# Raw-semaphore GNN plus top-2 MoE kernel: layer-norm statistics buffering and handshakes of the second GNN layer reworked

A Trainium2 kernel in raw Bass, reviewed for correctness before it was run.

## The reference

~~~python
import numpy as np
import jax
import jax.numpy as jnp
def _softmax(x, axis=-1):
    return jax.nn.softmax(x, axis=axis)
def _gelu(x):
    return jax.nn.gelu(x, approximate=True)
def _silu(x):
    return jax.nn.silu(x)
def _sigmoid(x):
    return jax.nn.sigmoid(x)
def _layernorm(x, axis=-1, eps=1e-05):
    m = jnp.mean(x, axis=axis, keepdims=True)
    v = jnp.var(x, axis=axis, keepdims=True)
    return (x - m) / jnp.sqrt(v + eps)
def _scatter_add(tgt, idx, src, axis=0):
    return tgt.at[idx].add(src)
def _segment_sum(src, seg, n):
    return jax.ops.segment_sum(src, seg, n)
kernel_name = 'mk_adj_ffn_d1_adj_r2_a4f6fe'
def setup_inputs(seed: int=0):
    np.random.seed(seed)
    _w = jnp.asarray
    def _rec_inputs():
        import jax
        import jax.numpy as jnp
        _gk = jax.random.key(seed)
        x = -0.0003929 + 0.9999 * jax.random.normal(jax.random.fold_in(_gk, 1), (32, 256, 128), jnp.float32)
        _w = (1.0 + jnp.arange(256, dtype=jnp.float32)) ** (-0.5)
        _w = _w / _w.mean()
        _pij = jnp.clip(0.015625 * _w[:, None] * _w[None, :], 0.0, 1.0)
        _a = jax.random.uniform(jax.random.fold_in(_gk, 2), (256, 256)) < _pij
        _a = jnp.logical_or(_a, jnp.swapaxes(_a, -1, -2))
        _a = jnp.logical_or(_a, jnp.eye(256, dtype=bool))
        _af = _a.astype(jnp.float32)
        _af = _af * jax.random.uniform(jax.random.fold_in(_gk, 3), (256, 256), jnp.float32, 0.05, 1)
        adj = _af
        return (x, adj)
    x, adj = _rec_inputs()
    def _L0_gnn_setup():
        import jax, jax.numpy as jnp
        import numpy as np
        EPS = 1e-05
        def _batchnorm(x, gamma, beta):
            mu = jnp.mean(x, axis=0)
            var = jnp.var(x, axis=0)
            return (x - mu) * jax.lax.rsqrt(var + EPS) * gamma + beta
        key = jax.random.key(seed)
        ks = jax.random.split(key, 4)
        b, n, d, h, o = (32, 1024, 128, 256, 128)
        features = jax.random.normal(ks[0], (b, n, d), dtype=jnp.float32)
        A = jax.random.uniform(ks[1], (n, n), dtype=jnp.float32)
        lim1 = float(np.sqrt(6.0 / (d + h)))
        W1 = jax.random.uniform(ks[2], (h, d), minval=-lim1, maxval=lim1, dtype=jnp.float32)
        b1 = jnp.zeros((h,), jnp.float32)
        lim2 = float(np.sqrt(6.0 / (h + o)))
        W2 = jax.random.uniform(ks[3], (o, h), minval=-lim2, maxval=lim2, dtype=jnp.float32)
        b2 = jnp.zeros((o,), jnp.float32)
        g1 = jnp.ones((h,), jnp.float32)
        be1 = jnp.zeros((h,), jnp.float32)
        g2 = jnp.ones((o,), jnp.float32)
        be2 = jnp.zeros((o,), jnp.float32)
        return {'features': features, 'A': A, 'W1': W1, 'b1': b1, 'g1': g1, 'be1': be1, 'W2': W2, 'b2': b2, 'g2': g2, 'be2': be2}
    _L0_gnn_all = _L0_gnn_setup()
    _L0_gnn_in = {k: v for k, v in _L0_gnn_all.items() if k in ('W1', 'b1', 'g1', 'be1', 'W2', 'b2', 'g2', 'be2')}
    del _L0_gnn_all
    def _L0_ffn_setup():
        import jax, jax.numpy as jnp
        import numpy as np
        B, S, D, E, H, K = (4, 2048, 128, 8, 256, 2)
        key = jax.random.key(seed)
        ks = jax.random.split(key, 6)
        x = jax.random.normal(ks[0], (B, S, D), jnp.float32)
        Wg = jax.random.normal(ks[1], (D, E), jnp.float32) * 0.02
        bg = jnp.zeros((E,), jnp.float32)
        W1 = jax.random.normal(ks[2], (E, D, H), jnp.float32) * 0.02
        b1 = jnp.zeros((E, H), jnp.float32)
        W2 = jax.random.normal(ks[3], (E, H, D), jnp.float32) * 0.02
        b2 = jnp.zeros((E, D), jnp.float32)
        return {'x': x, 'Wg': Wg, 'bg': bg, 'W1': W1, 'b1': b1, 'W2': W2, 'b2': b2}
    _L0_ffn_all = _L0_ffn_setup()
    _L0_ffn_in = {k: v for k, v in _L0_ffn_all.items() if k in ('Wg', 'bg', 'W1', 'b1', 'W2', 'b2')}
    del _L0_ffn_all
    return {'x': x, 'adj': adj, 'L0_gnn_W1': _L0_gnn_in['W1'], 'L0_gnn_b1': _L0_gnn_in['b1'], 'L0_gnn_g1': _L0_gnn_in['g1'], 'L0_gnn_be1': _L0_gnn_in['be1'], 'L0_gnn_W2': _L0_gnn_in['W2'], 'L0_gnn_b2': _L0_gnn_in['b2'], 'L0_gnn_g2': _L0_gnn_in['g2'], 'L0_gnn_be2': _L0_gnn_in['be2'], 'L0_ffn_Wg': _L0_ffn_in['Wg'], 'L0_ffn_bg': _L0_ffn_in['bg'], 'L0_ffn_W1': _L0_ffn_in['W1'], 'L0_ffn_b1': _L0_ffn_in['b1'], 'L0_ffn_W2': _L0_ffn_in['W2'], 'L0_ffn_b2': _L0_ffn_in['b2']}
def reference(x, adj, L0_gnn_W1, L0_gnn_b1, L0_gnn_g1, L0_gnn_be1, L0_gnn_W2, L0_gnn_b2, L0_gnn_g2, L0_gnn_be2, L0_ffn_Wg, L0_ffn_bg, L0_ffn_W1, L0_ffn_b1, L0_ffn_W2, L0_ffn_b2):
    import jax
    import jax.numpy as jnp
    def _L0_gnn_ref(features, A, W1, b1, g1, be1, W2, b2, g2, be2):
        import jax, jax.numpy as jnp
        import numpy as np
        EPS = 1e-05
        def _batchnorm(x, gamma, beta):
            mu = jnp.mean(x, axis=0)
            var = jnp.var(x, axis=0)
            return (x - mu) * jax.lax.rsqrt(var + EPS) * gamma + beta
        b, n, d = features.shape
        A_norm = A + jnp.eye(n, dtype=A.dtype)
        deg = jnp.sum(A_norm, axis=0) + jnp.sum(A_norm, axis=1) - jnp.diagonal(A_norm)
        dinv = jax.lax.rsqrt(deg)
        A_hat = A_norm * dinv[:, None] * dinv[None, :]
        agg = jnp.einsum('nm,bmd->bnd', A_hat, features)
        x = agg.reshape(-1, d)
        h = jax.nn.relu(_batchnorm(x @ W1.T + b1, g1, be1))
        out = h @ W2.T + b2
        out = _batchnorm(out, g2, be2)
        return out.reshape(b, n, -1)
    def _L0_ffn_ref(x, Wg, bg, W1, b1, W2, b2):
        import jax, jax.numpy as jnp
        import numpy as np
        B, S, D, E, H, K = (4, 2048, 128, 8, 256, 2)
        Bv, Sv, Dv = x.shape
        gate_scores = x @ Wg + bg
        _, idx = jax.lax.top_k(gate_scores, K)
        mask = jax.nn.one_hot(idx, E, dtype=x.dtype).sum(axis=-2)
        xf = x.reshape(-1, Dv)
        mf = mask.reshape(-1, E)
        h = jax.nn.gelu(jnp.einsum('td,edh->teh', xf, W1) + b1[None], approximate=False)
        y = jnp.einsum('teh,ehd->ted', h, W2) + b2[None]
        out = jnp.einsum('ted,te->td', y, mf)
        return out.reshape(Bv, Sv, Dv)
    x = x + _L0_gnn_ref(_layernorm(x, axis=-1), adj, L0_gnn_W1, L0_gnn_b1, L0_gnn_g1, L0_gnn_be1, L0_gnn_W2, L0_gnn_b2, L0_gnn_g2, L0_gnn_be2)
    x = x + _L0_ffn_ref(_layernorm(x, axis=-1), L0_ffn_Wg, L0_ffn_bg, L0_ffn_W1, L0_ffn_b1, L0_ffn_W2, L0_ffn_b2)
    return x
_drawn_inputs = setup_inputs
def setup_inputs(seed=0):
    import zlib
    import numpy as np
    out = dict(_drawn_inputs(seed))
    spreads = {'L0_gnn_b1': (0.0, 0.8),
     'L0_gnn_g1': (1.0, 0.2),
     'L0_gnn_be1': (0.0, 0.1),
     'L0_gnn_b2': (0.0, 0.8),
     'L0_gnn_g2': (1.0, 0.2),
     'L0_gnn_be2': (0.0, 0.1),
     'L0_ffn_bg': (0.0, 0.1),
     'L0_ffn_b1': (0.0, 0.489),
     'L0_ffn_b2': (0.0, 0.1)}
    factors = {}
    for name, (base, spread) in spreads.items():
        noise = np.random.default_rng([zlib.crc32(name.encode()), seed]).standard_normal(out[name].shape)
        drawn = base * np.exp(spread * noise) if base else spread * noise
        out[name] = jnp.asarray(drawn.astype(out[name].dtype))
    for name, factor in factors.items():
        out[name] = (out[name] * factor).astype(out[name].dtype)
    return out
~~~

## The kernel before

This version failed with a data race:

~~~text
RaceCondition: Single-core race (core 0)
WRITE(x_stats) without proper synchronization with prior op READ(x_stats) which is DVE instruction #25, but this WRITE is only synchronized with DVE instructions through #24.
Prior Instruction I-1191 : DVE BNStatsAggregate wait:S[ln_stats_step]>=2 out=[dt.float32@x_mv_set+8:[[16, 128], [1, 2]]] in=[dt.float32@x_stats_set:[[24, 128], [1, 6]]] 
Current Instruction I-1202 : DVE BNStats wait:S[x_loaded]>=3 out=[dt.float32@x_stats_set:[[24, 128], [1, 6]]] in=[dt.float32@x_sb_set+1024:[[8192, 128], [1, 128]]] 
~~~

~~~python
from contextlib import ExitStack
from itertools import count
import concourse.bass as bass
from concourse import mybir
F32 = mybir.dt.float32
F32R = mybir.dt.float32r
BF16 = mybir.dt.bfloat16
U32 = mybir.dt.uint32
ALU = mybir.AluOpType
ACT = mybir.ActivationFunctionType
AX_X = mybir.AxisListType.X
P = 128
EPS = 1e-5
def wait(engine, semaphore, value):
    if isinstance(value, int) and value <= 0:
        return
    engine.wait_ge(semaphore, value)
def gnn_moe_program(nc, x, adj, gw1, gb1, gg1, gbe1, gw2, gb2, gg2, gbe2, wg, bg, fw1, fb1, fw2, fb2, out):
    B, N, D = x.shape
    H = gw1.shape[0]
    E, _, FH = fw1.shape
    KT = N // P
    HT = H // P
    FT = FH // P
    BG = 2
    G = B // BG
    T = BG * N
    J = T // P
    PAIRS = G // 2
    LOADS = 8
    assert D == P and KT == 2 and HT == 2 and FT == 2 and T == 512 and G % LOADS == 0
    x_rows = x.rearrange("b (p k) d -> p b (k d)", k=KT)
    out_rows = out.rearrange("b (p k) d -> p b (k d)", k=KT)
    with ExitStack() as ctx:
        def sb(name, shape, dt):
            return ctx.enter_context(nc.sbuf_tensor(name, shape, dt))
        def sem(name):
            return ctx.enter_context(nc.semaphore(name))
        x_sb = sb("x_sb", [P, G * J, D], F32)
        h1 = sb("h1", [P, HT, G * T], F32)
        y = h1[:, 0, :]
        spare = h1[:, 1, :]
        ident = sb("ident", [P, P], F32)
        ident_bf = sb("ident_bf", [P, P], BF16)
        ones = sb("ones", [P, 2], F32)
        minus_half = sb("minus_half", [P, J], F32)
        expert_number = sb("expert_number", [P, J, E], F32)
        zero_col = sb("zero_col", [P, 1], F32)
        adj_sb = sb("adj_sb", [P, KT, N], F32)
        eye = sb("eye", [P, KT, N], F32)
        eye_adj = sb("eye_adj", [P, KT, N], F32)
        a_t = sb("a_t", [P, KT, N], F32)
        row_sum = sb("row_sum", [P, KT], F32)
        diag = sb("diag", [P, KT], F32)
        deg = sb("deg", [P, KT], F32)
        dinv = sb("dinv", [P, KT], F32)
        NV = 3 * HT + 3 + E * FT + E
        vec_rows = sb("vec_rows", [P, P], F32)
        vec = sb("vec", [P, P], F32)
        names, at = {}, 0
        for name, rows in (("gb1", HT), ("gg1", HT), ("gbe1", HT), ("gb2", 1), ("gg2", 1), ("gbe2", 1),
                            ("fb1", E * FT), ("fb2", E)):
            names[name] = at
            at += rows
        assert at == NV
        def column(name, k=0):
            return vec[:, names[name] + k:names[name] + k + 1]
        gw1_raw = sb("gw1_raw", [P, HT, D], F32)
        gw2_raw = sb("gw2_raw", [P, H], F32)
        gw_t = sb("gw_t", [P, 2 * HT, P], F32)
        bg_sb = sb("bg_sb", [P, E], F32)
        wg_raw = sb("wg_raw", [P, E], F32)
        wg_hi = sb("wg_hi", [P, E], F32R)
        wg_lo = sb("wg_lo", [P, E], F32R)
        W1C = E * FH
        W2C = E * FT * D
        fw_raw = sb("fw_raw", [P, W1C + W2C], F32)
        fw_hi = sb("fw_hi", [P, W1C + W2C], F32R)
        fw_lo = sb("fw_lo", [P, W1C + W2C], F32R)
        mask_bc = fw_raw[:].bitcast(BF16)[:, 0:2 * E * T].rearrange("p (u e t) -> p u e t", u=2, e=E)
        def w1(part, e, f):
            return part[:, e * FH + f * P:e * FH + (f + 1) * P]
        def w2(part, e, f):
            at = W1C + (e * FT + f) * D
            return part[:, at:at + D]
        phase_buf = sb("phase_buf", [P, 4 * T], F32)
        xln = phase_buf[:, 0:2 * T].rearrange("p (u j d) -> p u j d", u=2, j=J)
        agg_t = phase_buf[:, 2 * T:4 * T].rearrange("p (u t) -> p u t", u=2)
        h_relu = phase_buf[:, :].rearrange("p (u k t) -> p u k t", u=2, k=HT)
        x_stats = sb("x_stats", [P, J, 6], F32)
        x_mv = sb("x_mv", [P, 2, J, 2], F32)
        x_var = sb("x_var", [P, 2, J], F32)
        x_rstd = sb("x_rstd", [P, 2, J], F32)
        h_stats = sb("h_stats", [P, HT, G, 6], F32)
        h_mv = sb("h_mv", [P, HT, 2], F32)
        y_stats = sb("y_stats", [P, G, 6], F32)
        y_mv = sb("y_mv", [P, 2], F32)
        bn_var = sb("bn_var", [P, HT + 1], F32)
        bn_rstd = sb("bn_rstd", [P, HT + 1], F32)
        bn_scale = sb("bn_scale", [P, HT + 1], F32)
        bn_shift = sb("bn_shift", [P, HT + 1], F32)
        bn_mean_scaled = sb("bn_mean_scaled", [P, HT + 1], F32)
        at = 0
        def carve(count):
            nonlocal at
            at += count
            assert at <= G * T
            return spare[:, at - count:at]
        y_norm = carve(T)
        x_norm = carve(T).rearrange("p (j d) -> p j d", j=J)
        hid = carve(2 * FT * T).rearrange("p (r f t) -> p r f t", r=2, f=FT)
        y_masked = carve(2 * T).rearrange("p (r t) -> p r t", r=2)
        ffn_sum = carve(2 * T).rearrange("p (u t) -> p u t", u=2)
        out_sb = carve(2 * T).rearrange("p (u j d) -> p u j d", u=2, j=J)
        xt_hi = sb("xt_hi", [P, 2, T], F32R)
        xt_lo = sb("xt_lo", [P, 2, T], F32R)
        hid_hi = sb("hid_hi", [P, 2, FT, T], F32R)
        hid_lo = sb("hid_lo", [P, 2, FT, T], F32R)
        gate = sb("gate", [P, J, E], F32)
        gate_max = sb("gate_max", [P, J, 8], F32)
        gate_idx = sb("gate_idx", [P, J, 8], U32)
        picked = sb("picked", [P, 2, J, E], F32)
        mask = sb("mask", [P, E, J], BF16)
        mask_t = sb("mask_t", [E * J, P], BF16)
        mask_dram = nc.dram_tensor("mask_dram", (2, E * J, P), BF16).ap()
        psum = ctx.enter_context(nc.psum_tensor("psum", [P, 8, T], F32))
        agg_ps = psum[:, 0:2, :]
        h1_ps = psum[:, 2:6, :].rearrange("p (u k) t -> p u k t", u=2)
        y_ps = psum[:, 6:8, :]
        hid_ps = psum[:, 0:4, :].rearrange("p (r f) t -> p r f t", r=2)
        ffn_ps = psum[:, 4:6, :]
        work_a = psum[:, 6, :]
        work_b = psum[:, 7, :]
        const_ready = sem("const_ready")
        adj_loaded = sem("adj_loaded")
        vec_zeroed = sem("vec_zeroed")
        vec_loaded = sem("vec_loaded")
        gw_loaded = sem("gw_loaded")
        fw_loaded = sem("fw_loaded")
        x_load = [sem(f"x_load{i}") for i in range(LOADS)]
        x_loaded = sem("x_loaded")
        adj_step = sem("adj_step")
        deg_ready = sem("deg_ready")
        dinv_ready = sem("dinv_ready")
        col_sum_done = sem("col_sum_done")
        adj_scaled = sem("adj_scaled")
        adj_turned = sem("adj_turned")
        a_t_ready = sem("a_t_ready")
        weights_turned = sem("weights_turned")
        weights_ready = sem("weights_ready")
        wg_split = sem("wg_split")
        fw_split = sem("fw_split")
        ln_stats_step = sem("ln_stats_step")
        ln_mv_ready = sem("ln_mv_ready")
        ln_var_step = sem("ln_var_step")
        ln_rstd_ready = sem("ln_rstd_ready")
        xln_ready = sem("xln_ready")
        agg_done = sem("agg_done")
        agg_copied = sem("agg_copied")
        h1_done = sem("h1_done")
        h1_ready = sem("h1_ready")
        h1_counted = sem("h1_counted")
        bn_mv_ready = sem("bn_mv_ready")
        bn_var_step = sem("bn_var_step")
        bn_rstd_ready = sem("bn_rstd_ready")
        bn_step = sem("bn_step")
        bn_ready = sem("bn_ready")
        relu_done = sem("relu_done")
        y_done = sem("y_done")
        y_ready = sem("y_ready")
        y_counted = sem("y_counted")
        y_normed = sem("y_normed")
        y_turned = sem("y_turned")
        x2_ready = sem("x2_ready")
        x_normed = sem("x_normed")
        xt_done = sem("xt_done")
        xt_hi_ready = sem("xt_hi_ready")
        xt_lo_ready = sem("xt_lo_ready")
        gate_done = sem("gate_done")
        gate_step = sem("gate_step")
        mask_ready = sem("mask_ready")
        mask_turned = sem("mask_turned")
        mask_t_ready = sem("mask_t_ready")
        mask_stored = sem("mask_stored")
        mask_loaded = [sem(f"mask_loaded{u}") for u in range(2)]
        up_done = sem("up_done")
        gelu_done = sem("gelu_done")
        hi_done = sem("hi_done")
        lo_done = sem("lo_done")
        down_done = sem("down_done")
        masked = sem("masked")
        added = sem("added")
        sum_turned = sem("sum_turned")
        out_ready = sem("out_ready")
        out_stored = [sem(f"out_stored{u}") for u in range(2)]
        block = ctx.enter_context(nc.Block())
        register_numbers = count()
        def wait_apart(engine, semaphore, value):
            if not isinstance(value, int):
                with engine.register(f"wait_value{next(register_numbers)}") as register:
                    engine.reg_mov(register, value)
                    engine.wait_ge(vec_zeroed, 1)
                    engine.wait_ge(semaphore, register)
                return
            engine.wait_ge(vec_zeroed, 1)
            wait(engine, semaphore, value)
        def group_tiles(g):
            return x_sb[:, bass.ds(g * J, J), :]
        def group_columns(buf, g):
            return buf[:, bass.ds(g * T, T)]
        @block.sync
        def _(sp):
            sp.dma_start(adj_sb[:], adj.rearrange("(p k) m -> p k m", k=KT)).then_inc(adj_loaded, 16)
            per = B // LOADS
            def load_x(i):
                sp.dma_start(x_sb[:, i * per * KT:(i + 1) * per * KT, :].rearrange("p (b k) d -> p b (k d)", k=KT),
                             x_rows[:, i * per:(i + 1) * per, :]).then_inc(x_load[i], 16)
            load_x(0)
            wait(sp, vec_zeroed, 1)
            for name, source in (("gb1", gb1), ("gg1", gg1), ("gbe1", gbe1), ("gb2", gb2), ("gg2", gg2), ("gbe2", gbe2)):
                rows = source.shape[0] // P
                sp.dma_start(vec_rows[names[name]:names[name] + rows, :],
                             source.rearrange("(k p) -> k p", p=P)).then_inc(vec_loaded, 16)
            sp.dma_start(vec_rows[names["fb1"]:names["fb1"] + E * FT, :],
                         fb1.rearrange("e (f p) -> (e f) p", p=P)).then_inc(vec_loaded, 16)
            sp.dma_start(vec_rows[names["fb2"]:names["fb2"] + E, :], fb2).then_inc(vec_loaded, 16)
            sp.dma_start(gw1_raw[:], gw1.rearrange("(k p) d -> p k d", p=P)).then_inc(gw_loaded, 16)
            sp.dma_start(gw2_raw[:], gw2).then_inc(gw_loaded, 16)
            for i in range(1, LOADS):
                load_x(i)
            sp.dma_start(wg_raw[:], wg).then_inc(fw_loaded, 16)
            sp.dma_start(bg_sb[:], bg.unsqueeze(0).to_broadcast([P, E])).then_inc(fw_loaded, 16)
            sp.dma_start(fw_raw[:, 0:W1C].rearrange("p (e h) -> p e h", e=E),
                         fw1.rearrange("e d h -> d e h")).then_inc(fw_loaded, 16)
            sp.dma_start(fw_raw[:, W1C:W1C + W2C].rearrange("p (e f d) -> p e f d", e=E, f=FT),
                         fw2.rearrange("e (f p) d -> p e f d", p=P)).then_inc(fw_loaded, 16)
            for i in range(LOADS):
                wait(sp, x_load[i], 16)
                sp.sem_inc(x_loaded, G // LOADS)
            def spread_mask(g, i, u):
                wait(sp, mask_t_ready, g + 1)
                sp.dma_start(mask_dram[u], mask_t[:]).then_inc(mask_stored, 16)
                wait_apart(sp, mask_stored, g * 16 + 16)
                wait(sp, masked, (g - 1) * E)
                sp.dma_start(mask_bc[:, u].rearrange("p e t -> p (e t)"),
                             mask_dram[u].rearrange("r q -> (r q)").unsqueeze(0).to_broadcast([P, E * T])
                             ).then_inc(mask_loaded[u], 16)
            def store_out(g, u):
                wait_apart(sp, out_ready, g + 1)
                sp.dma_start(out_rows[:, bass.ds(g * BG, BG), :],
                             out_sb[:, u].rearrange("p (b k) d -> p b (k d)", k=KT)).then_inc(out_stored[u], 16)
            wait(sp, fw_split, 4)
            spread_mask(0, 0, 0)
            def turn(i, first=False, last=False):
                for u in range(2):
                    g = i * 2 + u
                    if not (first and u == 0):
                        store_out(g - 1, 1 - u)
                    if not (last and u == 1):
                        spread_mask(g + 1, i, 1 - u)
            turn(0, first=True)
            with sp.Fori(1, PAIRS - 1) as i:
                turn(i)
            turn(PAIRS - 1, last=True)
            store_out(G - 1, 1)
            for u in range(2):
                wait(sp, out_stored[u], PAIRS * 16)
        @block.gpsimd
        def _(pool):
            steps = 0
            def const(ins):
                nonlocal steps
                steps += 1
                ins.then_inc(const_ready, 1)
            pool.memset(vec_rows[:], 0.0).then_inc(vec_zeroed, 1)
            const(pool.memset(eye[:], 0.0))
            const(pool.memset(ident[:], 0.0))
            wait(pool, const_ready, steps)
            for k in range(KT):
                const(pool.affine_select(out=eye[:, k, :], in_=eye[:, k, :], compare_op=ALU.not_equal, fill=1.0,
                                         base=k, pattern=[[-1, N]], channel_multiplier=KT))
            const(pool.affine_select(out=ident[:], in_=ident[:], compare_op=ALU.not_equal, fill=1.0,
                                     base=0, pattern=[[-1, P]], channel_multiplier=1))
            const(pool.memset(ones[:], 1.0))
            const(pool.memset(minus_half[:], -0.5))
            for e in range(E):
                const(pool.memset(expert_number[:, :, e], float(e)))
            wait(pool, const_ready, steps)
            const(pool.tensor_copy(ident_bf[:], ident[:]))
            wait(pool, const_ready, steps)
            wait(pool, deg_ready, 1)
            pool.tensor_tensor(dinv[:], deg[:], minus_half[:, 0:KT], ALU.pow).then_inc(dinv_ready, 1)
            def layer_norm_rstd(n, u):
                wait_apart(pool, ln_mv_ready, n + 1)
                pool.tensor_scalar(x_var[:, u], x_mv[:, u, :, 1], EPS, None, ALU.add).then_inc(ln_var_step, 1)
                wait(pool, ln_var_step, n + 1)
                pool.tensor_tensor(x_rstd[:, u], x_var[:, u], minus_half[:], ALU.pow).then_inc(ln_rstd_ready, 1)
            def batch_norm_rstd(at, mean_var, count, done):
                wait(pool, bn_mv_ready, done)
                pool.tensor_scalar(bn_var[:, at:at + count], mean_var, EPS, None, ALU.add).then_inc(bn_var_step, 1)
                wait(pool, bn_var_step, done)
                pool.tensor_tensor(bn_rstd[:, at:at + count], bn_var[:, at:at + count], minus_half[:, 0:count],
                                   ALU.pow).then_inc(bn_rstd_ready, 1)
            with pool.Fori(0, PAIRS) as i:
                for u in range(2):
                    layer_norm_rstd(i * 2 + u, u)
            batch_norm_rstd(0, h_mv[:, :, 1], HT, 1)
            wait(pool, fw_loaded, 64)
            for a, b in ((0, W1C), (W1C, W1C + W2C)):
                pool.tensor_copy(fw_hi[:, a:b], fw_raw[:, a:b]).then_inc(fw_split, 1)
            wait(pool, fw_split, 2)
            for a, b in ((0, W1C), (W1C, W1C + W2C)):
                pool.tensor_tensor(fw_lo[:, a:b], fw_raw[:, a:b], fw_hi[:, a:b].bitcast(F32),
                                   ALU.subtract).then_inc(fw_split, 1)
            batch_norm_rstd(HT, y_mv[:, 1:2], 1, 2)
            layer_norm_rstd(G, 0)
            def turn(i, last=False):
                for u in range(2):
                    g = i * 2 + u
                    for e in range(E):
                        if e == 2 and not (last and u == 1):
                            layer_norm_rstd(g + 1 + G, 1 - u)
                        if e >= 1:
                            wait(pool, masked, g * E + e + 1)
                            wait(pool, added, g * (E - 1) + e - 1)
                            pool.tensor_tensor(ffn_sum[:, u], ffn_sum[:, u], y_masked[:, e % 2],
                                               ALU.add).then_inc(added, 1)
            turn(0)
            with pool.Fori(1, PAIRS - 1) as i:
                turn(i)
            turn(PAIRS - 1, last=True)
        @block.scalar
        def _(act):
            def evacuate_hidden(g, u):
                wait(act, h1_done, g + 1)
                for k in range(HT):
                    act.activation(group_columns(h1[:, k, :], g), h1_ps[:, u, k, :], ACT.Identity,
                                   bias=column("gb1", k)).then_inc(h1_ready, 1)
            def evacuate_aggregate(g, u):
                wait(act, agg_done, g + 1)
                act.copy(agg_t[:, u], agg_ps[:, u]).then_inc(agg_copied, 1)
            wait(act, weights_ready, 2)
            evacuate_aggregate(0, 0)
            evacuate_aggregate(1, 1)
            evacuate_hidden(0, 0)
            with act.Fori(0, PAIRS - 1) as i:
                for u in range(2):
                    evacuate_aggregate(i * 2 + 2 + u, u)
                    evacuate_hidden(i * 2 + 1 + u, 1 - u)
            evacuate_hidden(G - 1, 1)
            wait(act, bn_ready, 1)
            with act.Fori(0, PAIRS) as i:
                for u in range(2):
                    g = i * 2 + u
                    wait(act, y_done, g + 1)
                    for k in range(HT):
                        act.activation(h_relu[:, u, k, :], group_columns(h1[:, k, :], g), ACT.Relu,
                                       bias=bn_shift[:, k:k + 1], scale=bn_scale[:, k:k + 1]).then_inc(relu_done, 1)
            def split_hi_x(n, u):
                wait(act, xt_done, n + 1)
                act.copy(xt_hi[:, u], work_b).then_inc(xt_hi_ready, 1)
            split_hi_x(0, 0)
            def turn(i, last=False):
                for u in range(2):
                    g = i * 2 + u
                    for e in range(E):
                        q = g * E + e
                        r = e % 2
                        for f in range(FT):
                            wait(act, up_done, q * FT + f + 1)
                            if f == 0:
                                wait(act, lo_done, q - 1)
                            act.activation(hid[:, r, f, :], hid_ps[:, r, f, :], ACT.Gelu,
                                           bias=column("fb1", e * FT + f)).then_inc(gelu_done, 1)
                        wait(act, gelu_done, (q + 1) * FT)
                        wait(act, down_done, q - 1)
                        act.copy(hid_hi[:, r], hid[:, r]).then_inc(hi_done, 1)
                        if e == 4 and not (last and u == 1):
                            split_hi_x(g + 1, 1 - u)
            turn(0)
            with act.Fori(1, PAIRS - 1) as i:
                turn(i)
            turn(PAIRS - 1, last=True)
        @block.vector
        def _(dve):
            wait(dve, const_ready, 5)
            wait(dve, adj_loaded, 16)
            dve.tensor_tensor(adj_sb[:], adj_sb[:], eye[:], ALU.add).then_inc(adj_step, 1)
            wait(dve, adj_step, 1)
            dve.tensor_reduce(row_sum[:], adj_sb[:], AX_X, ALU.add).then_inc(adj_step, 1)
            dve.tensor_tensor(eye_adj[:], adj_sb[:], eye[:], ALU.mult).then_inc(adj_step, 1)
            wait(dve, adj_step, 3)
            dve.tensor_reduce(diag[:], eye_adj[:], AX_X, ALU.add).then_inc(adj_step, 1)
            wait(dve, col_sum_done, 1)
            dve.tensor_tensor(deg[:], work_a[:, 0:KT], row_sum[:], ALU.add).then_inc(adj_step, 1)
            wait(dve, adj_step, 5)
            dve.tensor_tensor(deg[:], deg[:], diag[:], ALU.subtract).then_inc(deg_ready, 1)
            wait(dve, weights_turned, 1)
            dve.tensor_copy(vec[:], h1_ps[:, 0, 0, 0:P]).then_inc(weights_ready, 1)
            wait(dve, weights_turned, 2)
            dve.tensor_copy(gw_t[:], h1_ps[:, 0, 1, :].rearrange("p (c q) -> p c q", q=P)).then_inc(weights_ready, 1)
            def layer_norm_stats(g, n, u):
                tiles = group_tiles(g)
                for j in range(J):
                    ins = dve.bn_stats(x_stats[:, j, :], tiles[:, j, :])
                ins.then_inc(ln_stats_step, 1)
                wait_apart(dve, ln_stats_step, n + 1)
                for j in range(J):
                    ins = dve.bn_aggr(x_mv[:, u, j, :], x_stats[:, j, :])
                ins.then_inc(ln_mv_ready, 1)
            def layer_norm_apply(target, g, n, u, ready):
                wait(dve, ln_rstd_ready, n + 1)
                tiles = group_tiles(g)
                for j in range(J):
                    ins = dve.tensor_scalar(target[:, j, :], tiles[:, j, :], x_mv[:, u, j, 0:1],
                                            x_rstd[:, u, j:j + 1], ALU.subtract, ALU.mult)
                ins.then_inc(ready, 1)
            def hidden_stats(g):
                wait_apart(dve, h1_ready, g * HT + HT)
                for k in range(HT):
                    ins = dve.bn_stats(h_stats[:, k, bass.ds(g, 1), :].rearrange("p a s -> p (a s)"),
                                       group_columns(h1[:, k, :], g))
                ins.then_inc(h1_counted, 1)
            wait(dve, x_loaded, 1)
            layer_norm_stats(0, 0, 0)
            wait(dve, dinv_ready, 1)
            for k in range(KT):
                dve.tensor_scalar(adj_sb[:, k, :], adj_sb[:, k, :], dinv[:, k:k + 1], None,
                                  ALU.mult).then_inc(adj_scaled, 1)
            wait(dve, adj_turned, 1)
            for k in range(KT):
                dve.tensor_scalar(a_t[:, k, :], work_b[:, k * N:(k + 1) * N], dinv[:, k:k + 1], None,
                                  ALU.mult).then_inc(a_t_ready, 1)
            def gnn_turn(i, first=False, last=False):
                for u in range(2):
                    g = i * 2 + u
                    if not (last and u == 1):
                        wait_apart(dve, x_loaded, g + 2)
                        layer_norm_stats(g + 1, g + 1, 1 - u)
                    wait(dve, agg_done, g - 1)
                    layer_norm_apply(xln[:, u], g, g, u, xln_ready)
                    if not (first and u == 0):
                        hidden_stats(g - 1)
            gnn_turn(0, first=True)
            with dve.Fori(1, PAIRS - 1) as i:
                gnn_turn(i)
            gnn_turn(PAIRS - 1, last=True)
            hidden_stats(G - 1)
            def batch_norm(at, count, mean, gamma, beta, done):
                wait(dve, bn_rstd_ready, done)
                c = slice(at, at + count)
                dve.tensor_tensor(bn_scale[:, c], bn_rstd[:, c], gamma, ALU.mult).then_inc(bn_step, 1)
                wait(dve, bn_step, 2 * done - 1)
                dve.tensor_tensor(bn_mean_scaled[:, c], mean, bn_scale[:, c], ALU.mult).then_inc(bn_step, 1)
                wait(dve, bn_step, 2 * done)
                dve.tensor_tensor(bn_shift[:, c], beta, bn_mean_scaled[:, c], ALU.subtract).then_inc(bn_ready, 1)
            wait(dve, h1_counted, G)
            for k in range(HT):
                ins = dve.bn_aggr(h_mv[:, k, :], h_stats[:, k].rearrange("p g s -> p (g s)"))
            ins.then_inc(bn_mv_ready, 1)
            batch_norm(0, HT, h_mv[:, :, 0], vec[:, names["gg1"]:names["gg1"] + HT],
                       vec[:, names["gbe1"]:names["gbe1"] + HT], 1)
            wait(dve, fw_loaded, 64)
            dve.tensor_copy(wg_hi[:], wg_raw[:]).then_inc(wg_split, 1)
            wait(dve, wg_split, 1)
            dve.tensor_tensor(wg_lo[:], wg_raw[:], wg_hi[:].bitcast(F32), ALU.subtract).then_inc(wg_split, 1)
            with dve.Fori(0, PAIRS) as i:
                for u in range(2):
                    g = i * 2 + u
                    wait(dve, y_done, g + 3)
                    dve.tensor_scalar(group_columns(y, g), y_ps[:, u], column("gb2"), None,
                                      ALU.add).then_inc(y_ready, 1)
                    wait_apart(dve, y_ready, g + 1)
                    dve.bn_stats(y_stats[:, bass.ds(g, 1), :].rearrange("p a s -> p (a s)"),
                                 group_columns(y, g)).then_inc(y_counted, 1)
            wait(dve, y_counted, G)
            dve.bn_aggr(y_mv[:], y_stats[:].rearrange("p g s -> p (g s)")).then_inc(bn_mv_ready, 1)
            batch_norm(HT, 1, y_mv[:, 0:1], column("gg2"), column("gbe2"), 2)
            wait(dve, bn_ready, 2)
            def norm_y(n):
                wait(dve, y_turned, n)
                dve.tensor_scalar(y_norm, group_columns(y, n), bn_scale[:, HT:HT + 1], bn_shift[:, HT:HT + 1],
                                  ALU.mult, ALU.add).then_inc(y_normed, 1)
            def add_residual(n, u):
                wait(dve, y_turned, n + 1)
                tiles = group_tiles(n)
                dve.tensor_tensor(tiles, work_a.rearrange("p (j d) -> p j d", j=J), tiles, ALU.add).then_inc(x2_ready, 1)
                wait_apart(dve, x2_ready, n + 1)
                layer_norm_stats(n, n + G, u)
            def norm_x(n, u):
                wait(dve, xt_done, n)
                layer_norm_apply(x_norm, n, n + G, u, x_normed)
            def split_lo_x(n, u):
                wait(dve, xt_hi_ready, n + 1)
                dve.tensor_tensor(xt_lo[:, u], work_b, xt_hi[:, u].bitcast(F32), ALU.subtract).then_inc(xt_lo_ready, 1)
            def pick_experts(n):
                wait(dve, gate_done, n + 1)
                bias = bg_sb[:].unsqueeze(1).to_broadcast([P, J, E])
                dve.tensor_tensor(gate[:], work_a[:, 0:J * E].rearrange("p (j e) -> p j e", j=J), bias,
                                  ALU.add).then_inc(gate_step, 1)
                wait_apart(dve, gate_step, n * 4 + 1)
                for j in range(J):
                    ins = dve.max(gate_max[:, j, :], gate[:, j, :])
                ins.then_inc(gate_step, 1)
                wait_apart(dve, gate_step, n * 4 + 2)
                for j in range(J):
                    ins = dve.max_index(gate_idx[:, j, :], gate_max[:, j, :], gate[:, j, :])
                ins.then_inc(gate_step, 1)
                wait(dve, gate_step, n * 4 + 3)
                for k in range(2):
                    ins = dve.tensor_tensor(picked[:, k], expert_number[:],
                                            gate_idx[:, :, k:k + 1].to_broadcast([P, J, E]), ALU.is_equal)
                ins.then_inc(gate_step, 1)
                wait(dve, gate_step, n * 4 + 4)
                wait(dve, mask_turned, n)
                dve.tensor_tensor(mask[:].rearrange("p e j -> p j e"), picked[:, 0], picked[:, 1],
                                  ALU.add).then_inc(mask_ready, 1)
            def copy_mask(n):
                wait(dve, mask_turned, n + 1)
                wait(dve, mask_stored, n * 16)
                dve.tensor_copy(mask_t[:], work_b[0:E * J, 0:P]).then_inc(mask_t_ready, 1)
            def mask_expert(g, e, i, u):
                q = g * E + e
                wait(dve, down_done, q + 1)
                if e == 0:
                    wait(dve, mask_loaded[u], i * 16 + 16)
                    wait(dve, sum_turned, g - 1)
                    target = ffn_sum[:, u]
                else:
                    wait(dve, added, g * (E - 1) + (e - 2 if e > 2 else 0))
                    target = y_masked[:, e % 2]
                dve.scalar_tensor_tensor(out=target, in0=ffn_ps[:, e % 2], scalar=column("fb2", e),
                                         in1=mask_bc[:, u, e, :], op0=ALU.add, op1=ALU.mult).then_inc(masked, 1)
            def split_lo_hidden(g, e):
                q = g * E + e
                wait(dve, hi_done, q + 1)
                wait(dve, down_done, q - 1)
                dve.tensor_tensor(hid_lo[:, e % 2], hid[:, e % 2], hid_hi[:, e % 2].bitcast(F32),
                                  ALU.subtract).then_inc(lo_done, 1)
            def finish(o, i, u):
                wait(dve, sum_turned, o + 1)
                wait(dve, out_stored[u], i * 16)
                dve.tensor_tensor(out_sb[:, u], work_b.rearrange("p (j d) -> p j d", j=J), group_tiles(o),
                                  ALU.add).then_inc(out_ready, 1)
            norm_y(0)
            add_residual(0, 0)
            norm_x(0, 0)
            split_lo_x(0, 0)
            pick_experts(0)
            copy_mask(0)
            def turn(i, first=False, last=False):
                for u in range(2):
                    g = i * 2 + u
                    prepare = not (last and u == 1)
                    for e in range(E):
                        q = g * E + e
                        if e >= 2:
                            mask_expert(g, e - 2, i, u)
                        elif not (first and u == 0):
                            mask_expert(g - 1, E - 2 + e, i, 1 - u)
                        if prepare:
                            if e == 0:
                                norm_y(g + 1)
                            if e == 1:
                                add_residual(g + 1, 1 - u)
                            if e == 3:
                                norm_x(g + 1, 1 - u)
                            if e == 4:
                                split_lo_x(g + 1, 1 - u)
                            if e == 6:
                                pick_experts(g + 1)
                            if e == 7:
                                copy_mask(g + 1)
                        if e == 5 and not (first and u == 0):
                            finish(g - 1, i if u else i - 1, 1 - u)
                        split_lo_hidden(g, e)
            turn(0, first=True)
            with dve.Fori(1, PAIRS - 1) as i:
                turn(i)
            turn(PAIRS - 1, last=True)
            for e in (E - 2, E - 1):
                mask_expert(G - 1, e, PAIRS - 1, 1)
            finish(G - 1, PAIRS - 1, 1)
        @block.tensor
        def _(pe):
            def turn_tiles(target, source, count):
                for j in range(count):
                    ins = pe.transpose(target[:, j * P:(j + 1) * P], source(j), ident[:])
                return ins
            wait(pe, const_ready, 16)
            wait(pe, adj_step, 1)
            for k in range(KT):
                for l in range(KT):
                    ins = pe.matmul(work_a[:, k:k + 1], adj_sb[:, l, k::KT], ones[:, 0:1],
                                    start=(l == 0), stop=(l == KT - 1))
            ins.then_inc(col_sum_done, 1)
            wait(pe, vec_loaded, 8 * 16)
            pe.transpose(h1_ps[:, 0, 0, 0:P], vec_rows[:], ident[:]).then_inc(weights_turned, 1)
            wait(pe, gw_loaded, 32)
            ins = turn_tiles(h1_ps[:, 0, 1, :],
                             lambda c: gw1_raw[:, c, :] if c < HT else gw2_raw[:, (c - HT) * P:(c - HT + 1) * P], 2 * HT)
            ins.then_inc(weights_turned, 1)
            wait(pe, adj_scaled, KT)
            ins = turn_tiles(work_b, lambda c: adj_sb[:, c % KT, (c // KT)::KT], KT * KT)
            ins.then_inc(adj_turned, 1)
            wait(pe, a_t_ready, KT)
            wait(pe, weights_ready, 2)
            def aggregate(g, u):
                wait(pe, xln_ready, g + 1)
                wait(pe, agg_copied, g - 1)
                for b in range(BG):
                    for k in range(KT):
                        ins = pe.matmul(agg_ps[:, u, b * N:(b + 1) * N], xln[:, u, b * KT + k, :], a_t[:, k, :],
                                        start=(k == 0), stop=(k == KT - 1))
                ins.then_inc(agg_done, 1)
            def hidden(g, u):
                wait(pe, agg_copied, g + 1)
                wait(pe, h1_ready, (g - 1) * HT)
                for k in range(HT):
                    ins = pe.matmul(h1_ps[:, u, k, :], gw_t[:, k, :], agg_t[:, u], start=True, stop=True)
                ins.then_inc(h1_done, 1)
            aggregate(0, 0)
            aggregate(1, 1)
            hidden(0, 0)
            aggregate(2, 0)
            hidden(1, 1)
            with pe.Fori(1, PAIRS - 1) as i:
                for u in range(2):
                    aggregate(i * 2 + 1 + u, 1 - u)
                    hidden(i * 2 + u, u)
            aggregate(G - 1, 1)
            hidden(G - 2, 0)
            hidden(G - 1, 1)
            pe.sem_inc(y_done, 2)
            with pe.Fori(0, PAIRS) as i:
                for u in range(2):
                    g = i * 2 + u
                    wait(pe, relu_done, g * HT + HT)
                    if True:
                        for k in range(HT):
                            ins = pe.matmul(y_ps[:, u], gw_t[:, HT + k, :], h_relu[:, u, k, :],
                                            start=(k == 0), stop=(k == HT - 1))
                    ins.then_inc(y_done, 1)
            def turn_y(n):
                wait(pe, y_normed, n + 1)
                wait(pe, gate_step, (n - 1) * 4 + 1)
                turn_tiles(work_a, lambda j: y_norm[:, j * P:(j + 1) * P], J).then_inc(y_turned, 1)
            def turn_x(n):
                wait(pe, x_normed, n + 1)
                wait(pe, mask_t_ready, n)
                turn_tiles(work_b, lambda j: x_norm[:, j, :], J).then_inc(xt_done, 1)
            def gate_scores(n, u):
                wait(pe, xt_lo_ready, n + 1)
                wait(pe, x2_ready, n + 1)
                for j in range(J):
                    c = slice(j * P, (j + 1) * P)
                    o = work_a[:, j * E:(j + 1) * E]
                    pe.matmul(o, xt_hi[:, u, c], wg_hi[:], start=True, stop=False)
                    pe.matmul(o, xt_hi[:, u, c], wg_lo[:], start=False, stop=False)
                    ins = pe.matmul(o, xt_lo[:, u, c], wg_hi[:], start=False, stop=True)
                ins.then_inc(gate_done, 1)
            def turn_mask(n):
                wait(pe, mask_ready, n + 1)
                wait(pe, out_ready, n - 1)
                pe.matmul(work_b[0:E * J, 0:P], mask[:].rearrange("p e j -> p (e j)"), ident_bf[:],
                          start=True, stop=True).then_inc(mask_turned, 1)
            def turn_sum(o, u):
                wait(pe, added, (o + 1) * (E - 1))
                wait(pe, xt_lo_ready, o + 2)
                turn_tiles(work_b, lambda j: ffn_sum[:, u, j * P:(j + 1) * P], J).then_inc(sum_turned, 1)
            def up(g, e, u):
                q = g * E + e
                if e == 0:
                    wait(pe, xt_lo_ready, g + 1)
                wait(pe, gelu_done, (q - 1) * FT)
                for f in range(FT):
                    o = hid_ps[:, e % 2, f, :]
                    pe.matmul(o, w1(fw_hi, e, f), xt_hi[:, u], start=True, stop=False)
                    pe.matmul(o, w1(fw_hi, e, f), xt_lo[:, u], start=False, stop=False)
                    pe.matmul(o, w1(fw_lo, e, f), xt_hi[:, u], start=False, stop=True).then_inc(up_done, 1)
            def down(g, e):
                q = g * E + e
                wait(pe, lo_done, q + 1)
                wait(pe, masked, q - 1)
                o = ffn_ps[:, e % 2]
                for f in range(FT):
                    pe.matmul(o, w2(fw_hi, e, f), hid_hi[:, e % 2, f, :], start=(f == 0), stop=False)
                    pe.matmul(o, w2(fw_hi, e, f), hid_lo[:, e % 2, f, :], start=False, stop=False)
                    ins = pe.matmul(o, w2(fw_lo, e, f), hid_hi[:, e % 2, f, :], start=False, stop=(f == FT - 1))
                ins.then_inc(down_done, 1)
            turn_y(0)
            turn_x(0)
            wait(pe, wg_split, 2)
            gate_scores(0, 0)
            turn_mask(0)
            wait(pe, fw_split, 4)
            def turn(i, first=False, last=False):
                for u in range(2):
                    g = i * 2 + u
                    prepare = not (last and u == 1)
                    for e in range(E):
                        up(g, e, u)
                        if prepare:
                            if e == 1:
                                turn_y(g + 1)
                            if e == 4:
                                turn_x(g + 1)
                            if e == 5:
                                gate_scores(g + 1, 1 - u)
                        if e == 5 and not (first and u == 0):
                            turn_sum(g - 1, 1 - u)
                        if e == 7 and prepare:
                            turn_mask(g + 1)
                        if e >= 2:
                            down(g, e - 2)
                        elif not (first and u == 0):
                            down(g - 1, E - 2 + e)
            turn(0, first=True)
            with pe.Fori(1, PAIRS - 1) as i:
                turn(i)
            turn(PAIRS - 1, last=True)
            for e in (E - 2, E - 1):
                down(G - 1, e)
            turn_sum(G - 1, 1)
_INS = ["x", "adj", "L0_gnn_W1", "L0_gnn_b1", "L0_gnn_g1", "L0_gnn_be1", "L0_gnn_W2", "L0_gnn_b2", "L0_gnn_g2",
        "L0_gnn_be2", "L0_ffn_Wg", "L0_ffn_bg", "L0_ffn_W1", "L0_ffn_b1", "L0_ffn_W2", "L0_ffn_b2"]
def kernel(**inputs):
    import numpy as _np
    import concourse.bacc as _bacc
    from concourse import mybir as _mybir
    from concourse.bass_utils import run_bass_kernel_spmd as _run
    nc = _bacc.Bacc("TRN2", target_bir_lowering=False, num_devices=1)
    arrays, args = {}, []
    for name in _INS:
        a = _np.ascontiguousarray(inputs[name])
        arrays[f"in_{name}_dram"] = a
        args.append(nc.dram_tensor(f"in_{name}_dram", a.shape, _mybir.dt.from_np(a.dtype), kind="ExternalInput").ap())
    shape = inputs["x"].shape
    out = nc.dram_tensor("out_0_dram", shape, _mybir.dt.float32, kind="ExternalOutput").ap()
    gnn_moe_program(nc, *args, out)
    r = _run(nc, [arrays], core_ids=[0])
    return r.results[0]["out_0_dram"]
~~~

## The change

The kernel runs a GNN layer with two batch norms, then a dense top-2-of-8 expert FFN, on five engines ordered by hand-written semaphores. This version gives the layer-norm statistics two buffers, so that one group's `bn_stats` no longer overwrites what the previous group's `bn_aggr` is reading. It also drops the `pe.sem_inc(y_done, 2)` head start of the second GNN layer. The first pair is peeled, ScalarE waits for the matmul of two groups earlier, VectorE waits for its own group, and TensorE waits on `y_ready` before it reuses a PSUM bank.

~~~diff
--- before.py
+++ after.py
@@ -86,9 +86,9 @@
         phase_buf = sb("phase_buf", [P, 4 * T], F32)
         xln = phase_buf[:, 0:2 * T].rearrange("p (u j d) -> p u j d", u=2, j=J)
         agg_t = phase_buf[:, 2 * T:4 * T].rearrange("p (u t) -> p u t", u=2)
         h_relu = phase_buf[:, :].rearrange("p (u k t) -> p u k t", u=2, k=HT)
-        x_stats = sb("x_stats", [P, J, 6], F32)
+        x_stats = sb("x_stats", [P, 2, J, 6], F32)
         x_mv = sb("x_mv", [P, 2, J, 2], F32)
         x_var = sb("x_var", [P, 2, J], F32)
         x_rstd = sb("x_rstd", [P, 2, J], F32)
         h_stats = sb("h_stats", [P, HT, G, 6], F32)
@@ -348,15 +348,18 @@
                     evacuate_aggregate(i * 2 + 2 + u, u)
                     evacuate_hidden(i * 2 + 1 + u, 1 - u)
             evacuate_hidden(G - 1, 1)
             wait(act, bn_ready, 1)
-            with act.Fori(0, PAIRS) as i:
-                for u in range(2):
-                    g = i * 2 + u
-                    wait(act, y_done, g + 1)
+            def relu(i):
+                for u in range(2):
+                    g = i * 2 + u
+                    wait(act, y_done, g - 1)
                     for k in range(HT):
                         act.activation(h_relu[:, u, k, :], group_columns(h1[:, k, :], g), ACT.Relu,
                                        bias=bn_shift[:, k:k + 1], scale=bn_scale[:, k:k + 1]).then_inc(relu_done, 1)
+            relu(0)
+            with act.Fori(1, PAIRS) as i:
+                relu(i)
             def split_hi_x(n, u):
                 wait(act, xt_done, n + 1)
                 act.copy(xt_hi[:, u], work_b).then_inc(xt_hi_ready, 1)
             split_hi_x(0, 0)
@@ -401,13 +404,13 @@
             dve.tensor_copy(gw_t[:], h1_ps[:, 0, 1, :].rearrange("p (c q) -> p c q", q=P)).then_inc(weights_ready, 1)
             def layer_norm_stats(g, n, u):
                 tiles = group_tiles(g)
                 for j in range(J):
-                    ins = dve.bn_stats(x_stats[:, j, :], tiles[:, j, :])
+                    ins = dve.bn_stats(x_stats[:, u, j, :], tiles[:, j, :])
                 ins.then_inc(ln_stats_step, 1)
                 wait_apart(dve, ln_stats_step, n + 1)
                 for j in range(J):
-                    ins = dve.bn_aggr(x_mv[:, u, j, :], x_stats[:, j, :])
+                    ins = dve.bn_aggr(x_mv[:, u, j, :], x_stats[:, u, j, :])
                 ins.then_inc(ln_mv_ready, 1)
             def layer_norm_apply(target, g, n, u, ready):
                 wait(dve, ln_rstd_ready, n + 1)
                 tiles = group_tiles(g)
@@ -466,9 +469,9 @@
             dve.tensor_tensor(wg_lo[:], wg_raw[:], wg_hi[:].bitcast(F32), ALU.subtract).then_inc(wg_split, 1)
             with dve.Fori(0, PAIRS) as i:
                 for u in range(2):
                     g = i * 2 + u
-                    wait(dve, y_done, g + 3)
+                    wait(dve, y_done, g + 1)
                     dve.tensor_scalar(group_columns(y, g), y_ps[:, u], column("gb2"), None,
                                       ALU.add).then_inc(y_ready, 1)
                     wait_apart(dve, y_ready, g + 1)
                     dve.bn_stats(y_stats[:, bass.ds(g, 1), :].rearrange("p a s -> p (a s)"),
@@ -630,18 +633,20 @@
                     hidden(i * 2 + u, u)
             aggregate(G - 1, 1)
             hidden(G - 2, 0)
             hidden(G - 1, 1)
-            pe.sem_inc(y_done, 2)
-            with pe.Fori(0, PAIRS) as i:
+            def second_layer(i):
                 for u in range(2):
                     g = i * 2 + u
                     wait(pe, relu_done, g * HT + HT)
-                    if True:
-                        for k in range(HT):
-                            ins = pe.matmul(y_ps[:, u], gw_t[:, HT + k, :], h_relu[:, u, k, :],
-                                            start=(k == 0), stop=(k == HT - 1))
+                    wait(pe, y_ready, g - 1)
+                    for k in range(HT):
+                        ins = pe.matmul(y_ps[:, u], gw_t[:, HT + k, :], h_relu[:, u, k, :],
+                                        start=(k == 0), stop=(k == HT - 1))
                     ins.then_inc(y_done, 1)
+            second_layer(0)
+            with pe.Fori(1, PAIRS) as i:
+                second_layer(i)
             def turn_y(n):
                 wait(pe, y_normed, n + 1)
                 wait(pe, gate_step, (n - 1) * 4 + 1)
                 turn_tiles(work_a, lambda j: y_norm[:, j * P:(j + 1) * P], J).then_inc(y_turned, 1)
~~~

## The check

The check is the build for the chip, then a run in the instruction-level simulator with its race detector on. The run must end, and the outputs must be finite and agree with the reference within bounds. The ways it can end:

A. it passes
B. a data race: two accesses to the same memory (SBUF, PSUM or DRAM) that nothing orders, a PSUM bank conflict among them
C. a semaphore race: a wait that different increments can meet, or an increment or clear that is not ordered with a wait and can change what the wait sees
D. deadlock or hang: instructions wait on each other for ever, whether the build finds the cycle, the simulator stops, or the run times out
E. NaN or inf turns up in an output or on the way
F. wrong values: finite, but they differ from the reference by more than the check allows
G. a read of memory that was never written or still holds another tile's data, or an access out of bounds
H. the build refuses the kernel: no space, an operand or instruction that the hardware rules do not allow, or a check of the builder such as low-precision accumulation
I. the chip stops the program with an error

## The review, before the run

Sizes: G=16 groups, PAIRS=8, J=4, E=8, FT=HT=2.

**x_stats (the old race).** `bn_stats` of group g+1 writes buffer (g+1)%2, last read by `bn_aggr` of group g-1. VectorE has already passed `wait(dve, ln_rstd_ready, n + 1)` in `layer_norm_apply` of g-1, and that chains through Pool back to that `bn_aggr`. The reported pair (group 2 against group 1) now uses different bytes. `x_mv` is rewritten only after `ln_stats_step`, raised by a VectorE instruction later than its last VectorE reader. The FFN phase has the same chain through `norm_x`. Safe.

**Second GNN layer.**
- `h_relu[:, u]`: ScalarE waits `y_done >= g-1`, so the matmul of g-2 has read it.
- `y_ps[:, u]`: TensorE waits `y_ready >= g-1`, so VectorE has read g-2.
- `y` over `h1[:, 0]`: VectorE waits `y_done >= g+1`, which follows both relu reads of that group.
- The peeled pair skips its non-positive waits. Counts end at 32 `relu_done`, 16 `y_done`, 16 `y_ready`. No cycle.
- `h_relu` over `xln`/`agg_t`: covered by `h1_done >= 16` and `bn_ready`.

**FFN buffers.**
- `hid` is protected by `lo_done >= q-1`; `hid_hi` and `hid_lo` by `down_done >= q-1`; `hid_ps` by `gelu_done`; `ffn_ps` by `masked >= q-1`.
- `y_masked` is protected by `added`; for e=1 and e=2 the wait on g*7 covers the previous group.
- `ffn_sum` waits `sum_turned >= g-1`; `out_sb` waits `out_stored[u]`; `mask_t` waits `mask_stored`; `mask_bc` waits `masked >= (g-1)*8`.
- `work_a` alternates `turn_y`, `add_residual`, `gate_scores` and the gate read, through `x2_ready` and `gate_step`.
- `work_b` alternates `turn_x`, `turn_sum` and `turn_mask`. Inside the loop `gate_scores` waits `xt_lo_ready >= g+2` before `turn_sum`, and `turn_mask` waits for `out_ready`.
- The DMA semaphores that repeat have one transfer in flight each; grouped loads wait for the full total (128, 32, 64).

**Steady-state progress.** Tracing e=0..7 across the engines finds no cycle. `norm_x` needs Pool, which needs `masked` g*8+2, and that is issued earlier in the same e=3 step.

**Tail, the least trusted place.** `turn_sum(o, u)` contains `wait(pe, xt_lo_ready, o + 2)`. The only increment of `xt_lo_ready` is in `split_lo_x`, called once per group:
- n=0 before the loop;
- n=1,2 in `turn(0)`;
- n=3..14 in the Fori over i=1..6;
- n=15 in the last turn at u=0. With u=1, `prepare` is false.

The total is 16. In the last turn `turn_sum(14)` asks for 16, which is met. The final `turn_sum(G - 1, 1)` has o=15 and asks for 17. Nothing can supply a seventeenth increment. TensorE stops there, `sum_turned` stays at 15, VectorE waits in `finish(G - 1, ...)` for 16, and SP never gets `out_ready` 16 in `store_out(G - 1, 1)`. The wait is not needed for `work_b` safety there: `added >= 112` already follows `finish(14)` in VectorE order. Still, `wait` skips only values at or below zero, so it is emitted. The diff does not touch this line, and the earlier race stopped the run long before it.

**Shapes, layout, numerics.** The node order 2p+k agrees between `x_rows`, `a_t` and `out_rows`. Mask rows (e j) flatten to e, t correctly. Batch-norm statistics cover 16 x 512 tokens. The spare region uses 12T of 16T. SBUF comes to roughly 197 KB per partition, under the 208 KiB that the Trainium skill's SBUF page leaves usable. The hi/lo F32R split should keep gate scores close to fp32. No unwritten read was found.

The remaining doubt is an ordering gap earlier in the FFN phase, which the simulator had not reached before.

A 2%, B 10%, C 3%, D 79%, E 1%, F 2%, G 1%, H 1%, I 1%

Forecast: D

## The result

The version deadlocked.

~~~text
DeadlockException: Deadlock detected!
simulate(): machine quiescent with 13 timeline(s) still parked — deadlock:
  core 0 I-189: parked on SemWait { wait: SyncWait { sync_type: semaphore, id: 168, ant_name: Some("out_ready"), wait_mode: sem_ge_imm, wait_value: Some(16), wait_reg: None }, receive_overhead_ns: 0 }
  core 0 I-2323: parked on SemWait { wait: SyncWait { sync_type: semaphore, id: 167, ant_name: Some("sum_turned"), wait_mode: sem_ge_imm, wait_value: Some(16), wait_reg: None }, receive_overhead_ns: 11 }
  core 0 I-3492: parked on DeviceAcquire { device: Engine { engine: PE, component: WAIT_STAGE }, role: OTHER, parts: DeviceParts { mask: 65535, mode: 0 } }
  core 0 I-3492: parked on SemWait { wait: SyncWait { sync_type: semaphore, id: 151, ant_name: Some("xt_lo_ready"), wait_mode: sem_ge_imm, wait_value: Some(17), wait_reg: None }, receive_overhead_ns: 29 }
  core 0 I-3493: parked on DeviceAcquire { device: Engine { engine: PE, component: WAIT_STAGE }, role: OTHER, parts: DeviceParts { mask: 65535, mode: 0 } }
  core 0 I-3494: parked on DeviceAcquire { device: Engine { engine: PE, component: WAIT_STAGE }, role: OTHER, parts: DeviceParts { mask: 65535, mode: 0 } }
  core 0 I-3495: parked on DeviceAcquire { device: Engine { engine: PE, component: WAIT_STAGE }, role: OTHER, parts: DeviceParts { mask: 65535, mode: 0 } }
  core 0 I-3500: parked on DeviceAcquire { device: Engine { engine: PE, component: WAIT_STAGE }, role: OTHER, parts: DeviceParts { mask: 65535, mode: 0 } }
  core 0 I-3502: parked on SemWait { wait: SyncWait { sync_type: semaphore, id: 97, ant_name: Some("barrier_Pool_Activation_PE_DVE_SP_release"), wait_mode: sem_ge_imm, wait_value: Some(1), wait_reg: None }, receive_overhead_ns: 4 }
  core 0 I-3510: parked on SemWait { wait: SyncWait { sync_type: semaphore, id: 96, ant_name: Some("barrier_Pool_Activation_PE_DVE_SP_gather"), wait_mode: sem_ge_imm, wait_value: Some(4), wait_reg: None }, receive_overhead_ns: 8 }
  The program has branches, so an instruction said to be still to come may never run.
  Core 0: PE is stuck at I-3492 (Matmult, kernel.py:591): xt_lo_ready (Sem151) is 16 and must be >= 17. Everything found on this core that adds to it has run; DVE I-2216 (TensorTensor, kernel.py:498) is the last in program order.
  Core 0: DVE is stuck at I-2323 (EventSemaphore, just before kernel.py:546): sum_turned (Sem167) is 15 and must be >= 16. PE I-3495 (Matmult, kernel.py:591) would add 1, but comes 3 instructions after I-3492, where PE is stuck.
[cut]
~~~

## The repair

A later version passed the same check. Against the failing version:

~~~diff
--- before.py
+++ after.py
@@ -669,9 +669,9 @@
                 wait(pe, out_ready, n - 1)
                 pe.matmul(work_b[0:E * J, 0:P], mask[:].rearrange("p e j -> p (e j)"), ident_bf[:],
                           start=True, stop=True).then_inc(mask_turned, 1)
-            def turn_sum(o, u):
+            def turn_sum(o, u, last=False):
                 wait(pe, added, (o + 1) * (E - 1))
-                wait(pe, xt_lo_ready, o + 2)
+                wait(pe, xt_lo_ready, G if last else o + 2)
                 turn_tiles(work_b, lambda j: ffn_sum[:, u, j * P:(j + 1) * P], J).then_inc(sum_turned, 1)
             def up(g, e, u):
                 q = g * E + e
@@ -726,7 +726,7 @@
             turn(PAIRS - 1, last=True)
             for e in (E - 2, E - 1):
                 down(G - 1, e)
-            turn_sum(G - 1, 1)
+            turn_sum(G - 1, 1, last=True)
 _INS = ["x", "adj", "L0_gnn_W1", "L0_gnn_b1", "L0_gnn_g1", "L0_gnn_be1", "L0_gnn_W2", "L0_gnn_b2", "L0_gnn_g2",
         "L0_gnn_be2", "L0_ffn_Wg", "L0_ffn_bg", "L0_ffn_W1", "L0_ffn_b1", "L0_ffn_W2", "L0_ffn_b2"]
 def kernel(**inputs):
~~~

## Which parts matter

Each of these was run through the same check:

- only the part of the repair at lines 672 to 674 (from `def turn_sum(o, u):`) of the failing version: deadlocked, as before

## Why

**The fault.** `turn_sum` on TensorE holds the line `wait(pe, xt_lo_ready, o + 2)`. After the last turn it is called once more as `turn_sum(G - 1, 1)`. With G = 16 this gives o = 15 and a wait for 17.

`xt_lo_ready` is raised in one place, `split_lo_x` on VectorE, once per group:
- n = 0 before the turns;
- n = 1 and 2 in `turn(0, first=True)`;
- n = 3 to 14 in the six trips of `dve.Fori(1, PAIRS - 1)`;
- n = 15 in the last turn at u = 0. At u = 1 `prepare` is false, so there is no n = 16.

That makes 16. `wait` drops only integer values at or below zero, so the wait for 17 is emitted. The tool agrees: `xt_lo_ready (Sem151) is 16 and must be >= 17`, and everything found that adds to it has run.

**Order of events.** VectorE's last `split_lo_x` has already run when TensorE, past `down(G - 1, e)`, reaches the first transpose of the final `turn_sum`, I-3492. This is not a cycle: TensorE waits for an increment that no instruction supplies.

The increment of `sum_turned` sits on the last of the four transposes, I-3495, behind the stuck one. VectorE has gone through its last `mask_expert` calls and stands in `finish(G - 1, PAIRS - 1, 1)`, where `wait(dve, sum_turned, o + 1)` asks for 16 and finds 15. The `out_ready` increment for group 15 comes after that wait. SP is therefore parked in `store_out(G - 1, 1)` on `out_ready` 16. The semaphores whose names begin with `barrier_` belong to the closing barrier, which cannot complete without these engines.

**Why the inner calls never stall on this wait.** Inside turn g, o = g - 1, so the wait asks for g + 1. TensorE has already waited for that value in `up(g, 0, u)`, through `wait(pe, xt_lo_ready, g + 1)`. The protection of the transposed x in `work_b` comes from `gate_scores`, which waits for g + 2 just before. Only the tail call, with o = 15, names a group beyond the last.

**The repair.** It has two halves. `turn_sum` gains `last=False` and waits for `G if last else o + 2`; the tail call passes `last=True`. Together they ask for 16, which is supplied.

The run of the definition alone deadlocked as before, because without the argument the tail call still computes 17. So the call-site line is needed as well. The call-site line alone would pass a keyword that the old definition does not accept (not run).

This cures the fault and does not merely silence the check. No group 16 is ever transposed into `work_b`, so there is nothing for a wait on a seventeenth increment to protect. The earlier contents, the sum of group 14, are read in `finish(14)`. That precedes `mask_expert(15, 7)` in VectorE order, and the tail's wait for `added` 112 depends on the latter. The repaired version passed with the race detector on.

**What the change under review did.** Its edits to `x_stats`, the relu loop and the second layer do not touch this wait. The version before contains the same line and the same tail call, but its run stopped at the race on `x_stats`.

**Not settled.** Removing the `xt_lo_ready` wait from `turn_sum` altogether, which the argument above suggests would also do, was not run. The tool's message is cut, so the remaining parked timelines are not shown.

## On a chip

It would hang on a chip: the wait is a plain semaphore comparison and no instruction in the program supplies the seventeenth increment, so group 15 is never stored. This rests on the count in the code and on the Trainium skill's page "Debugging Trainium Hangs", which lists unsatisfiable semaphore waits as a cause of hangs; no chip run is shown.

## The review in hindsight

The forecast was right, and for the cause the tool reports. The deciding step was to list every trip that raises `xt_lo_ready` (n = 0; 1, 2; 3 to 14; 15), reach 16, and set it against the tail: the final "`turn_sum(G - 1, 1)` has o=15 and asks for 17". The review then followed the stall to `sum_turned` 15 and `out_ready` 16, both of which appear in the message. It also checked that `wait` does not drop the value, and that the line lay outside the diff.

One step was right but could have gone further. The review said that the wait is not needed "there", meaning at the tail. Setting `o + 2` with o = g - 1 beside the wait in `up(g, 0, u)` shows that the inner calls ask for a value TensorE has already waited for. The 10% on a data race was for the FFN phase; the later version passed the race detector with that phase unchanged apart from this wait.

## What to carry to other kernels

When a helper with an index-dependent wait is also called after the loop, put the last index into the wait and compare it with the total number of increments over prologue, loop and final turn. A "next group" wait asks for one too many when no next group is prepared. When a change removes the first failure, read the code the earlier run never reached, not only the diff. A fix that adds a parameter whose default keeps the old value does nothing until the failing call passes it, as the partial run showed.
